# A change to a kernel

A Trainium2 kernel in raw Bass. Each change is traced through the code before it is run; then its result is given, and at the end why.

## The inputs

The reference program's inputs, by name, type and shape:

~~~text
L0_attn_a_hidden_states: float32 [8, 1024, 128]
L0_attn_a_conv_w: float32 [128, 4]
L0_attn_a_Wq: float32 [128, 64]
L0_attn_a_Wk: float32 [128, 64]
L0_attn_a_Wv: float32 [128, 128]
L0_attn_a_Wb: float32 [128, 4]
L0_attn_a_Wg: float32 [128, 128]
L0_attn_a_norm_w: float32 [32]
L0_attn_a_Wo: float32 [128, 128]
L0_attn_b_W_rkv: float32 [128, 384]
L0_attn_b_b_rkv: float32 [384]
L0_attn_b_W_o: float32 [128, 128]
L0_attn_b_b_o: float32 [128]
L0_attn_b_nu_log: float32 [128]
L0_attn_b_gamma_log: float32 [128]
L0_ffn_router_w: float32 [8, 128]
L0_ffn_w_fc: float32 [8, 128, 512]
L0_ffn_b_fc: float32 [8, 512]
L0_ffn_w_proj: float32 [8, 512, 128]
L0_ffn_b_proj: float32 [8, 128]
~~~

## The kernel

This version passes the check below. Parts that the changes do not touch are left out, as marked.

~~~python
from contextlib import ExitStack
import concourse.bass as bass
from concourse import mybir
F32 = mybir.dt.float32
F32R = mybir.dt.float32r
U32 = mybir.dt.uint32
ALU = mybir.AluOpType
ACT = mybir.ActivationFunctionType
AXX = mybir.AxisListType.X
P = 128
D = 128
HEADS = 4
DK = 16
DKP = 32
DV = 32
RH = DV + DK
C = 32
Q = P // C
# ... lines 19 to 23 left out
def bc(ap, axis, n):
    v = ap.unsqueeze(axis)
    shape = list(v.shape)
    shape[axis] = n
    return v.to_broadcast(shape)
class Chain:
    def __init__(self, eng, sem):
        self.eng, self.sem, self.base, self.k = eng, sem, 0, 0
    def mark(self, ins):
        ins.then_inc(self.sem, 1)
        self.k += 1
        return self.k
    def link(self, ins):
        self.mark(ins)
        self.wait()
    def wait(self, k=None):
        self.eng.wait_ge(self.sem, self.base + (self.k if k is None else k))
# ... lines 41 to 46 left out
def hybrid_kernel(nc, ap, out, phases=4):
    assert phases == 4
    B, L, _ = ap["hidden"].shape
    NB = B * L // P
    BPB = L // P
    E, _, HID = ap["w_fc"].shape
    HC = HID // P
    GB = 4
# ... lines 55 to 58 left out
    ROW = D + 2 * E
    TO = D + E
# ... lines 61 to 64 left out
    GPB = BPB // GB
    assert GPB == 2 and B == 2 * Q and L == B * P
    CG = BPB // 2
    NCK = L // C
    NPROJ = 2 * HEADS * DK + 2 * HEADS * DV + HEADS
    KW = HEADS * DK
    KQ, V0, G0, B0 = 2 * HEADS * DK, 2 * HEADS * DK, 2 * HEADS * DK + HEADS * DV, NPROJ - HEADS
    ctx = ExitStack()
    with ctx:
        delta_ctx = ExitStack()
        def sb(name, shape, dt=F32):
            return ctx.enter_context(nc.sbuf_tensor(name, [P] + shape, dt))
        def sb1(name, shape, dt=F32):
            return delta_ctx.enter_context(nc.sbuf_tensor(name, [P] + shape, dt))
        def sem(name):
            return ctx.enter_context(nc.semaphore(name))
        ps = ctx.enter_context(nc.psum_tensor("ps", [P, 8, 512], F32))
        x = sb("x", [NB, D])
        ident = sb("ident", [P])
        head_of = sb("head_of", [2, 1])
        mcol = sb("mcol", [2, P // (2 * DK)])
        m_p = sb("m_p", [C])
        neg_half = sb("neg_half", [NB])
# ... lines 88 to 94 left out
        filler = sb("filler", [GB, ROW])
        ones_row = sb("ones_row", [P])
# ... lines 97 to 103 stand in the diff
        bo_row = sb("bo_row", [D])
        nu_col = sb("nu_col", [1])
# ... lines 106 to 112 left out
        before = sb("before", [P])
        half_br = sb("half_br", [1])
        stats = sb("stats", [BPB, 6])
        mv = sb("mv", [BPB, 2])
        unused = sb("unused", [1])
        pool_unused = sb("pool_unused", [4])
        rstd = sb("rstd", [BPB])
        y = sb("y", [BPB, D])
# ... lines 121 to 126 stand in the diff
        prep_ctx.close()
        yTf = sb("yTf", [L])
# ... lines 129 to 141 left out
        at = sb("at", [2, BPB, E])
        slot = sb("slot", [2, BPB])
# ... lines 144 to 150 stand in the diff
        th = sb1("th", [BPB, HEADS])
        beta = sb1("beta", [BPB, HEADS])
        nbeta = sb1("nbeta", [BPB, HEADS])
        sq = sb1("sq", [BPB, KQ])
        ss = sb1("ss", [BPB, 2 * HEADS])
        rn = sb1("rn", [BPB, 2 * HEADS])
        kn = sb1("kn", [3, BPB, KW])
        qn = sb1("qn", [BPB, KW])
        R = sb1("R", [2, BPB, HEADS, RH])
        kT = sb1("kT", [CG, P])
        qT = sb1("qT", [3, CG, P])
        kqm = sb1("kqm", [CG, 2, 2, P])
        gp = sb1("gp", [3, BPB, HEADS, C])
        n_c = sb1("n_c", [BPB, HEADS, C])
        n_p = sb1("n_p", [C, C])
        t_p = sb1("t_p", [C, C])
        prod_all = sb1("prod", [2 * SUB * SUB])
        prod = prod_all[:, :].rearrange("p (b m l) -> p b m l", b=2, m=SUB)
        prod2 = prod_all[:, :].rearrange("p (m l) -> p m l", m=SUB)
        t_c = sb1("t_c", [BPB, HEADS, C])
        u = sb1("u", [2, BPB, HEADS * DV])
        wk = sb1("wk", [2, 2, KW])
        wT = sb1("wT", [2, CG, P])
        vp = sb1("vp", [2, 2, HEADS * DV])
        S = sb1("S", [2, Q, 2 * DV])
        oq = sb1("oq", [2, 2, HEADS * DV])
        o = sb1("o", [2, BPB, HEADS * DV])
        osq = sb1("osq", [GB, P])
        ro = sb1("ro", [2, GB * HEADS])
        oT = sb1("oT", [GT])
        def flat(v):
            return v.rearrange("p s t -> p (s t)")
        def diagonal_blocks(t, i, what):
            start, dims = {
                "ml": (0, [[C, i], [1, i]]),
                "row": (C * i, [[1, i]]),
                "row out": (i, [[C, i]]),
            }[what]
            return bass.AP(tensor=t[:, :, :].tensor, offset=t[:, :, :].offset + start,
                           ap=[list(t[:, :, :].ap[0]), [SUB * C + SUB, 2]] + dims)
# ... lines 191 to 218 left out
        orow = sb("orow", [2, GB, D])
# ... lines 220 to 222 left out
        rs = (hidf[:, :, :].rearrange("p c g -> p (c g)"),
              ysc[:, :, :, :].rearrange("p a n r -> p (a n r)")[:, 0:2 * L])
        rs = tuple(v.rearrange("p (z n d) -> p z n d", z=2, d=D) for v in rs)
# ... lines 226 to 229 left out
        res = [nc.dram_tensor(f"res{m}", [2 * B * L, D], F32, kind="Internal").ap() for m in range(2)]
        SEMS = {}
        def s(name):
            if name not in SEMS:
                SEMS[name] = sem(name)
# ... lines 235 to 241 stand in the diff
        UW = ((34, 37), (9, 13))
        POST = (28, 1)
        R_VAR, R_RSTD, R_Y, R_T, R_LG, R_CHOOSE, R_TANH, R_RANK, R_WEIGH, R_PLACE = 10, 11, 13, 15, 17, 18, 19, 19, 20, 21
        R_SEND = (24, 28, 32, 36)
        SLOTS = 42
        BK_O, BK_P, BK_B, BK_A = 4, 5, 6, 7
        def route_banks(g):
            return (BK_P,) * 4 if g < B else (0, 1, 2, 3)
# ... lines 250 to 256 stand in the diff
        def prep_in(sp, k):
            e, kind = divmod(k, 2)
            if k >= 2:
                sp.wait_ge(s("p_lo"), k - 1)
            src = ap["w_proj"][e].rearrange("(c p) n -> p c n", p=P) if kind else ap["w_fc"][e]
            dst = raw[:, k % 2, :].rearrange("p (c n) -> p c n", c=HC) if kind else raw[:, k % 2, :]
            sp.dma_start(dst, src).then_inc(s(f"p_in{k % 2}"), 16)
        @block.sync
        def _(sp):
            def load_group(g):
                for r in range(2):
                    for j in range(Q):
                        src = ap["hidden"][Q * r + j, g * P:(g + 1) * P, :].rearrange("(c t) d -> t c d", t=C)
                        sp.dma_start(x_g[rows_of(j), g, :, r, :], src).then_inc(s(f"x_in{g % 2}"), 16)
            load_group(0)
            kw = HEADS * DK
            vw = HEADS * DV
            loads = [
                (conv_w[:, :], ap["conv_w"]),
# ... lines 276 to 283 stand in the diff
            for g in range(1, B):
                sp.wait_ge(s(f"x_in{(g - 1) % 2}"), 16 * B * ((g - 1) // 2 + 1))
# ... lines 286 to 288 left out
            for k in range(N_PREP):
                e, kind = divmod(k, 2)
# ... lines 291 to 300 left out
            def moe_sync(m):
# ... lines 302 to 304 left out
                for e in range(E):
                    end = sp.value_load(end_u[0:1, e:e + 1], min_val=0, max_val=SPARE - GT)
                    sp.dma_start(xs[bass.ds(end, GT), :].rearrange("(p j) c -> p j c", j=GB), filler[:, :, :])\
# ... lines 308 to 351 left out
        def _(pool):
            ch = Chain(pool, s("pool_chain"))
            pool.memset(ident[:, :], 0.0)
            pool.memset(neg_half[:, :], -0.5)
            pool.memset(e_col[:, :], E_CONST)
            pool.memset(ones_row[:, :], 1.0)
            pool.memset(yT[:, 0, :, :, 0:3], 0.0)
            pool.memset(t_p[:, :, :], 0.0)
            ch.link(pool.memset(m_p[:, :], 1.0))
            pool.affine_select(out=ident[:, :], in_=ident[:, :], compare_op=ALU.not_equal, fill=1.0,
                               base=0, pattern=[[-1, P]], channel_multiplier=1)
            t_diag = t_p[:, :, :]
            pool.affine_select(out=t_diag, in_=t_diag, compare_op=ALU.not_equal, fill=1.0,
                               base=0, pattern=[[1, C], [-1, C]], channel_multiplier=0)
# ... lines 366 to 386 left out
            for q in range(Q):
                r = slice(C * q, C * q + C)
                ins = pool.affine_select(out=m_p[r, :], in_=m_p[r, :], compare_op=ALU.is_ge, fill=0.0,
# ... lines 390 to 399 stand in the diff
                    pool.tensor_tensor(rn[:, :, :], ss[:, :, :],
                                       neg_half[:, 0:2 * HEADS * BPB].rearrange("p (n h) -> p n h", n=BPB),
# ... lines 402 to 418 stand in the diff
                    pool.indirect_dma_start(
                        xs[:, :], bass.IndirectOffsetOnAxis(slot_u[:, g % 2, k, n:n + 1], 0),
                        ysc[:, g % 2, n, :], None).then_inc(s(f"moe_sent{g % 2}"), 16)
# ... lines 422 to 427 left out
            pool.wait_ge(s("w_in"), 16 * N_W)
            pool.tensor_tensor(lam[:, 2:3], e_col[:, :], nu_col[:, :], ALU.pow)
            ch.link(pool.tensor_tensor(lam[:, 1:2], nu_col[:, :], ga_col[:, :], ALU.add))
            ch.link(pool.tensor_scalar(lam[:, 2:3], lam[:, 2:3], -1.0, None, ALU.mult))
            ch.link(pool.tensor_tensor(lam[:, 1:2], e_col[:, :], lam[:, 1:2], ALU.pow))
            pool.tensor_scalar(lam[:, 1:2], lam[:, 1:2], -1.0, None, ALU.add)
            pool.tensor_tensor(lam[:, 0:1], e_col[:, :], lam[:, 2:3], ALU.pow)
            pool.tensor_scalar(half_br[:, :], b_rkv[:, 0:1], 0.5, None, ALU.mult).then_inc(s("lam_ready"), 1)
# ... lines 436 to 455 left out
            def moe_pool(m):
                def sm(name):
                    return s(f"moe_{name}")
                for t in range(m * NT, (m + 1) * NT):
                    pool.wait_ge(sm("row"), t + 1)
                    for j in range(GB):
                        pool.indirect_dma_start(
                            res[m][:, :], bass.IndirectOffsetOnAxis(idt[:, t % IR, j:j + 1], 0),
                            orow[:, t % 2, j, :], None, bounds_check=2 * B * L - 1, oob_is_err=False).then_inc(sm(f"put{t % 2}"), 16)
# ... lines 465 to 473 stand in the diff
        def _(ve):
# ... lines 475 to 481 stand in the diff
                carry_wait()
# ... lines 483 to 517 stand in the diff
                    if t == A_NORM + 2 + half:
                        ve.wait_ge(s("d_sq"), g * GPB + half + 1)
                        marks["ss"] = ch.mark(ve.tensor_reduce(ss[:, hb], sq[:, hb].rearrange("p n (h d) -> p n h d", d=DK),
                                                               AXX, ALU.add))
                if t == A_NORM + 4:
                    ch.wait(marks["ss"])
                    ve.tensor_scalar(ss[:, :, :], ss[:, :, :], NORM_MIN_SQ, None, ALU.max).then_inc(s("d_ss"), 1)
                for k, (dst, c0, h0) in enumerate(((kn[:, g % 3], 0, 0), (qn[:, :, :], KW, HEADS))):
                    if t == A_KN + k:
                        ve.wait_ge(s("d_rn"), g + 1)
                        ve.tensor_tensor(dst.rearrange("p n (h d) -> p n h d", d=DK),
                                         kqv[:, :, c0:c0 + KW].rearrange("p n (h d) -> p n h d", d=DK),
                                         bc(rn[:, :, h0:h0 + HEADS], 3, DK), ALU.mult).then_inc(s("d_kn"), 1)
                if t == A_R:
                    ve.tensor_scalar(beta[:, :, :], th[:, :, :], 0.5, 0.5, ALU.mult, ALU.add)
                    marks["beta"] = ch.mark(ve.tensor_scalar(nbeta[:, :, :], th[:, :, :], -0.5, -0.5, ALU.mult, ALU.add))
                for half in range(GPB):
                    hb = slice(half * GB, (half + 1) * GB)
                    if t == A_R + 1 + half:
                        ch.wait(marks["beta"])
                        if g >= 2:
                            ve.wait_ge(s("d_uwp"), (g - 1) * CG)
                        ve.tensor_tensor(R[:, g % 2, hb, :, 0:DV],
                                         kqv[:, hb, V0:V0 + HEADS * DV].rearrange("p n (h d) -> p n h d", d=DV),
                                         bc(beta[:, hb, :], 3, DV), ALU.mult)
                if t == A_R + 3:
                    ve.wait_ge(s("d_kn"), 2 * g + 1)
                    ve.tensor_tensor(R[:, g % 2, :, :, DV:RH], kn[:, g % 3].rearrange("p n (h d) -> p n h d", d=DK),
                                     bc(beta[:, :, :], 3, DK), ALU.mult).then_inc(s("d_R"), 1)
                c, odd = divmod(t - A_GRAM, 2)
                if 0 <= c < CG and not odd:
# ... lines 549 to 551 left out
                    ve.tensor_tensor(n_c[:, both].rearrange("p n (a h) t -> p (n a) h t", h=2), grams[:, :, :, 0],
                                     bc(nbeta[:, both].rearrange("p n (a h) -> p (n a) h", h=2), 3, C), ALU.mult)
                    ve.tensor_tensor(gp[:, g % 3, both].rearrange("p n (a h) t -> p (n a) h t", h=2), grams[:, :, :, 1],
                                     bc(bc(m_p[:, :], 1, 2), 1, 4), ALU.mult).then_inc(s("d_gp"), 1)
            def row_of_inverse(g, t, step):
# ... lines 557 to 560 left out
                if 1 <= i < C and step == 0:
                    if i == 1:
                        ve.wait_ge(s("d_np"), g + 1)
                    else:
                        ch.wait(marks["row"])
# ... lines 566 to 572 left out
                if 1 <= i < C and step == 1:
                    ch.wait(marks["prod"])
# ... lines 575 to 579 left out
            def stage_b(g, t):
                if t == B_TC:
                    ch.wait(marks["row"])
# ... lines 583 to 586 left out
            def stage_c(g, t):
                c, k = divmod(t, C_STEP)
                if c < CG:
                    at = g * CG + c
                    both = slice(2 * c, 2 * c + 2)
                    def by_pair(v):
                        return v.rearrange("p n (a d) -> p (n a) d", d=2 * DV)
                    if k == 1:
                        ve.wait_ge(s("d_ws"), at + 1)
                        ve.wait_ge(s("d_uw"), at + 1)
                        ve.tensor_tensor(by_pair(vp[:, at % 2]), by_pair(u[:, g % 2, both]), ps[:, 0:4, WS0:WS0 + 2 * DV],
                                         ALU.subtract).then_inc(s("d_vp"), 1)
                    if k == 3 and at + 1 < NCK:
                        ve.wait_ge(s("d_kv"), at + 1)
                        for h in range(2):
                            cols = slice(DV * h, DV * h + DV)
                            ins = ve.scalar_tensor_tensor(S[:, (at + 1) % 2, :, cols], ps[:, 0:4, KV0 + DV * h:KV0 + DV * h + DV],
                                                          head_of[:, h, 0:1], S[:, at % 2, :, cols], ALU.mult, ALU.add)
# ... lines 605 to 611 left out
            def post(g, half, t):
                k = t - POST[half]
                blocks = slice(half * GB, (half + 1) * GB)
                gs4 = gs[:, g % 4, blocks, :]
                o4 = o[:, g % 2, blocks, :]
                if k == 1:
                    ve.wait_ge(s("d_osq"), g * GPB + half + 1)
                    ch.link(ve.tensor_reduce(ro[:, half], osq[:, :, :].rearrange("p n (h d) -> p (n h) d", d=DV),
                                             AXX, ALU.add))
# ... lines 621 to 627 stand in the diff
                    ve.wait_ge(s("d_ro"), g * GPB + half + 1)
                    ve.tensor_tensor(o4.rearrange("p n (h d) -> p (n h) d", d=DV),
                                     gs4.rearrange("p n (h d) -> p (n h) d", d=DV),
                                     bc(ro[:, half], 2, DV), ALU.mult).then_inc(s("d_og"), 1)
                if k == 8:
                    ve.wait_ge(s("d_out"), g * GPB + half + 1)
                    xg = x[:, g * BPB + half * GB:g * BPB + (half + 1) * GB, :]
# ... lines 635 to 648 stand in the diff
                for j in range(BPB):
                    ins = ve.max(top[:, j, :], lg[:, j, :])
# ... lines 651 to 653 left out
                k = ch.mark(ins)
                ve.tensor_tensor(dlt[:, :], top[:, :, 1], top[:, :, 0], ALU.subtract).then_inc(s("moe_dlt"), 1)
                ch.wait(k)
                ch.link(ve.tensor_copy(idxf[:, :, :], idx[:, :, 0:2]))
                for k in range(2):
                    ins = ve.tensor_tensor(oh[:, k], bc(iota8[:, :], 1, BPB), bc(idxf[:, :, k], 2, E), ALU.is_equal)
                ch.link(ins)
                ve.tensor_tensor(hit[:, :, :], oh[:, 0], oh[:, 1], ALU.add).then_inc(s("moe_hit"), 1)
# ... lines 662 to 667 stand in the diff
                ch.link(ins)
                ch.mark(ve.tensor_tensor(ysc[:, g % 2, :, D:D + E], ohw[:, 0], ohw[:, 1], ALU.add))
                ch.mark(ve.scalar_tensor_tensor(ysc[:, g % 2, :, TO:TO + E], oh[:, 1], float(B * L),
                                                bc(ids[:, g % B * BPB:(g % B + 1) * BPB], 2, E), ALU.mult, ALU.add))
            def place(g):
# ... lines 673 to 677 left out
                ch.link(ve.tensor_tensor_scan(run[:, g % 2].rearrange("p e n -> p (e n)"),
                                              restart[:, :, :].rearrange("p e n -> p (e n)"),
                                              tot[:, :, :].rearrange("p e n -> p (e n)"), 0.0, ALU.mult, ALU.add))
                ch.link(ve.tensor_tensor(pos[:, :, :], run[:, g % 2], total, ALU.subtract))
                ch.link(ve.tensor_tensor(pos[:, :, :], pos[:, :, :],
                                         ps[:, route_banks(g)[3], 0:BPB * E].rearrange("p (n e) -> p e n", n=BPB), ALU.add))
                ch.link(ve.tensor_tensor(at[:, :, :, :], oh[:, :, :, :],
                                         bc(pos[:, :, :].rearrange("p e n -> p n e"), 1, 2), ALU.mult))
                ch.link(ve.tensor_reduce(slot[:, :, :], at[:, :, :, :], AXX, ALU.add))
                if g >= 2:
                    ve.wait_ge(s(f"moe_sent{g % 2}"), 16 * 2 * BPB * (g // 2))
                ve.tensor_copy(slot_u[:, g % 2], slot[:, :, :]).then_inc(s("moe_slot"), 1)
            def stage_r(g, t):
                if t == R_VAR:
                    if g == 0:
# ... lines 693 to 700 stand in the diff
                    weigh(g)
                if t == R_PLACE:
                    place(g)
            def prep_low(i, t):
                k, left = divmod(t - 2, 5)
                if i in (-2, -1) and left == 0 and 0 <= k < E:
                    k += (i + 2) * E
                    ve.wait_ge(s("p_hi"), k + 1)
                    ve.tensor_tensor(hl[:, 1, :], raw[:, k % 2, :], hl[:, 0, :].bitcast(F32), ALU.subtract)\
                        .then_inc(s("p_lo"), 1)
            ve.wait_ge(s("consts"), 1)
            by_head = ident[:, :].rearrange("p (a h d) -> p h a d", h=2, d=DK)
# ... lines 713 to 737 left out
            def route_vector(m):
                def sm(name):
                    return s(f"moe_{name}")
                def table():
                    last = run[:, 1 - B % 2, :, BPB - 1]
                    ve.tensor_copy(end_u[:, :], last).then_inc(sm("ends"), 1)
                    ch.link(ve.tensor_tensor(n_e[:, :], last, first[:, :], ALU.subtract))
                    ch.link(ve.tensor_tensor(over[:, :, :], bc(steps[:, :], 1, E), bc(n_e[:, :], 2, B * L // GT), ALU.is_lt))
                    ch.link(ve.tensor_reduce(t_e[:, :], over[:, :, :], AXX, ALU.add))
                    ch.link(ve.tensor_tensor_scan(t_end[:, :], ones_row[:, 0:E], t_e[:, :], 0.0, ALU.mult, ALU.add))
                    ch.link(ve.tensor_tensor(t_at[:, :], t_end[:, :], t_e[:, :], ALU.subtract))
                    ve.tensor_tensor(in_e[:, :, :], bc(tiles[:, :], 2, E), bc(t_at[:, :], 1, NT + 1), ALU.is_ge)
                    ve.tensor_tensor(in_f[:, :, :], bc(tiles[:, :], 2, E), bc(t_end[:, :], 1, NT + 1), ALU.is_ge)
                    ch.link(ve.scalar_tensor_tensor(row0[:, :], t_at[:, :], float(-GT), first[:, :], ALU.mult, ALU.add))
                    ch.link(ve.tensor_tensor(in_e[:, :, :], in_e[:, :, :], in_f[:, :, :], ALU.subtract))
                    ch.link(ve.tensor_tensor(in_f[:, :, :], in_e[:, :, :], bc(iota8[:, :], 1, NT + 1), ALU.mult))
                    ch.link(ve.tensor_reduce(tab[:, 1], in_f[:, :, :], AXX, ALU.add))
                    ch.link(ve.tensor_scalar(row0[:, :], row0[:, :], float(-SPARE), None, ALU.add))
                    ch.link(ve.scalar_tensor_tensor(in_f[:, :, :], bc(tiles[:, :], 2, E), float(GT), bc(row0[:, :], 1, NT + 1),
                                                    ALU.mult, ALU.add))
                    ch.link(ve.tensor_tensor(in_f[:, :, :], in_f[:, :, :], in_e[:, :, :], ALU.mult))
                    ch.link(ve.tensor_reduce(tab[:, 0], in_f[:, :, :], AXX, ALU.add))
                    ch.link(ve.tensor_scalar(tab[:, 0], tab[:, 0], float(SPARE), None, ALU.add))
                    ve.tensor_copy(tab_u[:, :, :], tab[:, :, :]).then_inc(sm("tab"), 1)
# ... lines 762 to 768 stand in the diff
                table()
            def moe_vector(m):
                def sm(name):
                    return s(f"moe_{name}")
                def tokens_low(t):
# ... lines 774 to 776 left out
                    ve.tensor_tensor(yTl[:, t % 2, :], ps[:, 4, :], yTh[:, t % 2, :].bitcast(F32), ALU.subtract)\
                        .then_inc(sm("yl"), 1)
                def weights(t):
# ... lines 780 to 784 left out
                    own = bc(bc(wb[:, b, OH:OH + E].bitcast(F32), 1, 2), 1, GB)
                    ch.link(ve.tensor_tensor(wsel[:, :, :, :], xt[:, b, :, D:ROW].rearrange("p j (z e) -> p j z e", z=2),
                                             own, ALU.mult))
                    ch.link(ve.tensor_reduce(wts[:, t % IR], wsel[:, :, :, :], AXX, ALU.add))
                    ve.tensor_copy(idt[:, t % IR, :], wts[:, t % IR, :, 1]).then_inc(sm("wts"), 1)
                def hidden_low(t, c):
# ... lines 791 to 795 left out
                    ve.tensor_tensor(hidl[:, t % 2, c, :], hidf[:, c, :], hidh[:, t % 2, c, :].bitcast(F32), ALU.subtract)\
                        .then_inc(sm("lo"), 1)
                def rows(t):
                    ve.wait_ge(sm("oT2"), t + 1)
                    if t >= 2:
                        ve.wait_ge(sm(f"put{t % 2}"), 16 * GB * puts(t - 1, t % 2))
                    ve.tensor_tensor(orow[:, t % 2], ps[:, 6, :].rearrange("p (j c) -> p j c", j=GB),
                                     bc(wts[:, t % IR, :, 0], 2, D), ALU.mult).then_inc(sm("row"), 1)
# ... lines 804 to 806 left out
                for t in range(t0, t1 + 2):
# ... lines 808 to 810 left out
                    for c in range(HC):
                        if t < t1:
                            hidden_low(t, c)
                        if c == 1 and t >= t0 + 2:
                            rows(t - 2)
# ... lines 816 to 825 left out
            def linrec_vector():
                def residual(b):
                    for half in range(GPB):
                        ve.wait_ge(s("l_out"), b * GPB + half + 1)
                        xg = x[:, bass.ds(b * BPB + half * GB, GB), :]
                        ve.tensor_tensor(xg, xg, ps[:, half, :].rearrange("p (n c) -> p n c", n=GB), ALU.add)\
                            .then_inc(s("l_x"), 1)
                def batch(b, p, first=False, last=False):
                    for half in range(GPB):
                        ve.wait_ge(s("l_k"), b * GPB + half + 1)
                        here = slice(Q * half, Q * half + Q)
                        ins = ve.scalar_tensor_tensor(l_kv[:, here, 1:1 + P],
                                                      ps[:, 4 + 3 * half, :].rearrange("p (q t) -> p q t", t=P),
                                                      b_rkv[:, 2:3], l_k[p][:, here, 1:1 + P], ALU.add, ALU.mult)
                        ins.then_inc(s("l_kv"), 1)
                    ve.wait_ge(s("l_kv"), (b + 1) * GPB)
                    ch.mark(ve.tensor_tensor_scan(flat(l_u1), flat(l_dec), flat(l_kv), 0.0, ALU.mult, ALU.add))
                    ch.mark(ve.tensor_tensor_scan(flat(l_u2), flat(l_dec), flat(l_k[p]), 0.0, ALU.mult, ALU.add))
                    if not first:
# ... lines 845 to 851 stand in the diff
                    ch.mark(ve.tensor_copy(carry[:, :], l_u1[:, :, P]))
                    ch.wait()
                    ve.scalar_tensor_tensor(flat(l_u2), flat(l_k[p]), lam[:, 1:2], flat(l_u2), ALU.mult, ALU.add)\
# ... lines 855 to 862 stand in the diff
                    ve.wait_ge(s("l_r"), b + 1)
                    if not first:
                        ve.wait_ge(s("l_out"), b * GPB)
                    ve.tensor_tensor(l_x.rearrange("p (c q t) -> p c q t", c=CG, t=C),
                                     l_u1[:, :, 1:1 + P].rearrange("p q (c t) -> p c q t", t=C),
                                     l_r[p].rearrange("p (q c t) -> p c q t", c=CG, t=C), ALU.mult).then_inc(s("l_xT"), 1)
                ve.wait_ge(s("lam_ready"), 1)
                ve.memset(l_dec[:, :, 0:1], 0.0)
                ve.memset(l_kv[:, :, 0:1], 0.0)
# ... lines 872 to 879 stand in the diff
                batch(B - 1, 1, last=True)
                residual(B - 1)
# ... lines 882 to 887 left out
        def _(act):
            loads = [
# ... lines 890 to 895 left out
                (bpr_rows[0:E, :], ap["b_proj"]),
            ]
# ... lines 898 to 904 stand in the diff
                        tile = ps[:, BK_A, :].rearrange("p (c j t) -> p c j t", c=CG, j=Q)
                        if g + 1 < B:
                            if g >= 1:
                                act.wait_ge(s("d_conv"), (g - 1) * GPB + r + 1)
                            act.copy(yT[:, (g + 1) % 2, r, :, 0:3], tile[:, CG - 1, :, C - 3:C])
                        if g >= 2:
# ... lines 911 to 921 stand in the diff
                    act.wait_ge(s("d_proj"), g * BPB + n + 1)
                    if n == 0:
# ... lines 924 to 926 left out
                    bank = (BK_A, BK_B)[n % 2]
                    act.copy(kqv[:, n, :], ps[:, bank, 0:G0])
                    act.activation(th[:, n, :], ps[:, bank, B0:NPROJ], ACT.Tanh, scale=0.5)
                    act.activation(gs[:, g % 4, n, :], ps[:, bank, G0:B0], ACT.Silu).then_inc(s("d_kqv"), 1)
                half = t - (A_NORM + 1)
                if 0 <= half < GPB:
                    hb = slice(half * GB, (half + 1) * GB)
                    act.wait_ge(s("d_kqv"), g * BPB + (half + 1) * GB)
                    act.wait_ge(s("d_ss"), g)
                    act.activation(sq[:, hb], kqv[:, hb, 0:KQ], ACT.Square).then_inc(s("d_sq"), 1)
                for z in range(2):
                    if t == A_KQT + 1 + 2 * z:
# ... lines 939 to 942 left out
                        turned = ps[:, BK_A, :].rearrange("p (c t) -> p c t", t=P)
# ... lines 944 to 949 left out
                        for h in range(2):
                            ins = act.activation(kqm[:, :, h, z, :], turned, ACT.Copy, scale=head_of[:, h, 0:1])
                        ins.then_inc(s("d_kqTs"), 1)
            def applied(g, c):
# ... lines 954 to 958 left out
                uw = ps[:, BK_B, 0:2 * HEADS * RH].rearrange("p (n h d) -> p n h d", n=2, h=HEADS)
                act.copy(wk[:, c % 2].rearrange("p n (h d) -> p n h d", h=HEADS), uw[:, :, :, DV:RH])
                act.copy(u[:, g % 2, 2 * c:2 * c + 2].rearrange("p n (h d) -> p n h d", h=HEADS), uw[:, :, :, 0:DV])\
# ... lines 962 to 965 left out
            def stage_c(g, t):
                c, k = divmod(t, C_STEP)
                if c < CG and k == 1:
# ... lines 969 to 972 left out
                    act.copy(oq[:, at % 2].rearrange("p n (a d) -> p (n a) d", d=2 * DV), ps[:, 0:4, QS0:QS0 + 2 * DV])\
# ... lines 974 to 980 left out
            def post(g, half, t):
# ... lines 982 to 984 left out
                    act.wait_ge(s("d_oss"), g * GPB + half)
                    act.activation(osq[:, :, :], o[:, g % 2, half * GB:(half + 1) * GB, :], ACT.Square).then_inc(s("d_osq"), 1)
# ... lines 987 to 992 stand in the diff
                    act.copy(yTf[:, half * GT:(half + 1) * GT], ps[:, route_banks(g)[half], :]).then_inc(s("moe_yf"), 1)
            def route_tanh(g):
# ... lines 995 to 1000 stand in the diff
                    route_tanh(g)
            def prep_high(i, t):
                k, left = divmod(t - 2, 5)
# ... lines 1004 to 1009 left out
            for i in range(-3, B + 1):
                for t in range(SLOTS):
# ... lines 1012 to 1026 left out
                    if i == -3 and t == L_T + GPB:
                        act.wait_ge(s("setup_T"), 1)
                        act.copy(routerT[:, :], ps[:, 0, 0:E])
                        act.wait_ge(s("fillers"), 1)
                        act.copy(cst[:, :, 0:HC], ps[:, 0, 128:128 + E * HC].rearrange("p (e c) -> p e c", e=E))
# ... lines 1032 to 1037 stand in the diff
                def sm(name):
                    return s(f"moe_{name}")
# ... lines 1040 to 1044 left out
                def hidden(t, c):
# ... lines 1046 to 1051 left out
                    ins = act.activation(hidf[:, c, :], ps[:, c, :], ACT.Gelu_apprx_tanh, bias=b_col)
                    if c < 2:
                        ins = act.activation(hidh[:, t % 2, c, :], ps[:, c, :], ACT.Gelu_apprx_tanh, bias=b_col)
                    ins.then_inc(sm("hf"), 1)
                def outputs(t):
# ... lines 1057 to 1059 left out
                    act.activation(out_t[:, t % 2, :], ps[:, 5, :], ACT.Identity, bias=wb[:, t % XB, BP:BP + 1].bitcast(F32))\
# ... lines 1061 to 1063 left out
                for t in range(t0, t1 + 1):
# ... lines 1065 to 1068 left out
                            hidden(t, c)
                    if t > t0:
# ... lines 1071 to 1077 stand in the diff
                                 ps[:, half, :].rearrange("p (c j t) -> p c j t", c=CG, t=C)).then_inc(s("l_yT"), 1)
                    for half in range(GPB):
                        hs = slice(half * GT, half * GT + GT)
                        act.wait_ge(s("l_rkv"), b * GPB + half + 1)
                        if half == 0 and not (type(b) is int and b < 2):
                            act.wait_ge(s("l_xT"), b)
                        act.activation(l_k[p][:, Q * half:Q * half + Q, 1:1 + P],
                                       ps[:, 3 + 3 * half, :].rearrange("p (q t) -> p q t", t=P),
                                       ACT.Exp, bias=b_rkv[:, 1:2]).then_inc(s("l_k"), 1)
                        act.activation(l_r[p][:, hs], ps[:, 2 + 3 * half, :], ACT.Tanh, bias=half_br[:, :], scale=0.5)\
# ... lines 1088 to 1100 stand in the diff
        @block.tensor
        def _(pe):
            pe.wait_ge(s("consts"), 1)
            def stage_l(g, t):
                r = t - L_T
                if 0 <= r < 2:
                    for c in range(CG):
                        n = 2 * c + r
                        pe.wait_ge(s("d_y"), g * BPB + n + 1)
                        pe.wait_ge(s("d_yT"), g * GPB + r)
# ... lines 1111 to 1116 stand in the diff
                    pe.wait_ge(s("d_h"), g * GPB + n % 2 + 1)
                    bank = (BK_A, BK_B)[n % 2]
                    if n >= 2:
                        pe.wait_ge(s("d_kqv"), g * BPB + n - 1)
                    if n == 0:
                        pe.wait_ge(s("d_kqTs"), 2 * g)
# ... lines 1123 to 1126 left out
                for z in range(2):
                    if t == A_KQT + 2 * z:
                        src = (kn[:, g % 3], qn[:, :, :])[z]
                        pe.wait_ge(s("d_kn"), 2 * g + z + 1)
                        pe.wait_ge(s("d_yT"), min(g + 2, B) * GPB)
                        pe.wait_ge(s("d_kqTs"), 2 * g + z)
                        for c in range(CG):
                            ins = pe.transpose(ps[:, BK_A, c * P:(c + 1) * P],
                                               src[:, 2 * c:2 * c + 2, :].rearrange("p n d -> p (n d)"), ident[:, :])
                        ins.then_inc(s("d_kqT"), 1)
                c, odd = divmod(t - A_GRAM, 2)
                if 0 <= c < CG and not odd:
                    pe.wait_ge(s("d_kqTs"), 2 * g + 2)
# ... lines 1140 to 1142 left out
                    for j in range(Q):
# ... lines 1144 to 1148 left out
            def apply(g, late, t):
                for k in range(2):
                    c = 2 * late + k
                    at = g * CG + c
                    if t == UW[late][k]:
# ... lines 1154 to 1156 left out
                        pe.wait_ge(s("d_kqv"), min(g + 2 + late, B) * BPB)
                        for n in range(2):
                            for h in range(HEADS):
                                k0 = (n * HEADS + h) * RH
# ... lines 1161 to 1224 left out
            def route_turn(g):
                for half in range(GPB):
# ... lines 1227 to 1231 left out
                    for j in range(GB):
                        n = half * GB + j
                        pe.wait_ge(s("moe_y"), g * BPB + n + 1)
# ... lines 1235 to 1259 left out
            for i in range(-3, B + 1):
                for t in range(SLOTS):
# ... lines 1262 to 1275 left out
                    if i == -3 and t == L_T + GPB:
                        pe.wait_ge(s("w_in"), 16 * N_W)
# ... lines 1278 to 1340 left out
            def linrec_tensor():
                def front(b):
                    for half in range(GPB):
                        if not (type(b) is int and b < 2):
                            pe.wait_ge(s("l_x"), (b - 1) * GPB + half + 1)
                        for j in range(CG):
                            n = 2 * j + half
                            pe.wait_ge(s("l_y"), b * BPB + n + 1)
# ... lines 1349 to 1401 left out
~~~

## The check

Each version is built for the chip and then run in the instruction-level simulator with its race detector on. The run must end, and the outputs must be finite and agree with the reference within bounds. A version can fail by a data race, a semaphore race, a deadlock, NaN or inf, wrong values, a read of memory that it has not written, or a refusal by the build. The simulator fills memory that was never written with NaN and refuses most reads of bytes that still belong to an earlier tile.

## Change 1, to the kernel above

~~~diff
--- before.py
+++ after.py
@@ -97,7 +97,8 @@
         conv_w = sb("conv_w", [4])
         w_all = sb("w_all", [NPROJ])
         wo = sb("wo", [D])
-        normw = sb("normw", [DV])
+        norm_col = sb("norm_col", [1])
+        tap = sb("tap", [4, P])
         w_rkv = sb("w_rkv", [3 * D])
         b_rkv = sb("b_rkv", [3])
         w_o = sb("w_o", [D])
@@ -121,6 +122,8 @@
         r_stats = sb("r_stats", [BPB, 6])
         r_mv = sb("r_mv", [BPB, 2])
         r_rstd = sb("r_rstd", [BPB])
+        shift = sb("shift", [BPB])
+        r_shift = sb("r_shift", [BPB])
         prep_ctx = ExitStack()
         raw = prep_ctx.enter_context(nc.sbuf_tensor("raw", [P, 2, HID], F32))
         hl = prep_ctx.enter_context(nc.sbuf_tensor("hl", [P, 2, HID], F32R))
@@ -144,7 +147,6 @@
         slot_u = sb("slot_u", [2, 2, BPB], U32)
         ysc = sb("ysc", [2, BPB, ROW])
         yT = sb1("yT", [2, 2, Q, 3 + P])
-        hT = sb1("hT", [2, Q, P])
         hS = sb1("hS", [CG, 2, Q, C])
         kqv = sb1("kqv", [BPB, G0])
         gs = sb1("gs", [4, BPB, HEADS * DV])
@@ -235,7 +237,7 @@
             return SEMS[name]
         block = ctx.enter_context(nc.Block())
         x_g = x[:, :, :].rearrange("p (g c r) d -> p g c r d", c=CG, r=2)
-        L_VAR, L_RSTD, L_Y, L_T, L_CONV = 1, 2, 4, 9, 32
+        L_VAR, L_RSTD, L_Y, L_T, L_CONV = 1, 2, 4, 9, (28, 32)
         A_PROJ, A_NORM, A_KN, A_R, A_KQT, A_GRAM = 0, 8, 20, 22, 26, 33
         B_INV, B_TC = 1, 32
         C_STEP = 10
@@ -250,7 +252,7 @@
         WS0, QS0, KV0 = 0, 2 * DV, 0
         def rows_of(k):
             return slice(C * k, C * k + C)
-        N_W = 17
+        N_W = 20
         N_PREP = 2 * E
         def puts(t, p):
             return (t + 1 - p) // 2
@@ -276,8 +278,8 @@
                 (w_all[:, 0:kw], ap["Wk"]), (w_all[:, kw:2 * kw], ap["Wq"]),
                 (w_all[:, V0:V0 + vw], ap["Wv"]), (w_all[:, G0:G0 + vw], ap["Wg"]),
                 (w_all[:, B0:NPROJ], ap["Wb"]), (wo[:, :], ap["Wo"]),
-                (normw[:, :], ap["norm_w"].partition_broadcast(P)),
             ]
+            loads += [(norm_col[DV * h:DV * h + DV, :], ap["norm_w"].rearrange("(p a) -> p a", a=1)) for h in range(HEADS)]
             with nc.allow_non_contiguous_dma(reason="a few hundred 4-byte elements, once"):
                 for dst, src in loads:
                     sp.dma_start(dst, src).then_inc(s("w_in"), 16)
@@ -390,10 +392,13 @@
                                          base=0, pattern=[[1, C]], channel_multiplier=-1)
             ch.link(ins)
             ch.eng.sem_inc(s("consts"), 1)
+            def power(rstd, shift):
+                ch.link(pool.tensor_tensor(rstd[:, :], rstd[:, :], neg_half[:, 0:BPB], ALU.pow))
+                return pool.tensor_tensor(shift[:, :], shift[:, :], rstd[:, :], ALU.mult)
             def stage_l(g, t):
                 if t == L_RSTD:
                     pool.wait_ge(s("d_var"), g + 1)
-                    pool.tensor_tensor(rstd[:, :], rstd[:, :], neg_half[:, 0:BPB], ALU.pow).then_inc(s("d_rstd"), 1)
+                    power(rstd, shift).then_inc(s("d_rstd"), 1)
             def stage_a(g, t):
                 if t == A_NORM + 5:
                     pool.wait_ge(s("d_ss"), g + 1)
@@ -402,17 +407,13 @@
                                        ALU.pow).then_inc(s("d_rn"), 1)
             def post(g, half, t):
                 k = t - POST[half]
-                if k == 0:
-                    gs4 = gs[:, g % 4, half * GB:(half + 1) * GB, :].rearrange("p n (h d) -> p (n h) d", d=DV)
-                    pool.wait_ge(s("d_kqv"), (g + 1) * BPB)
-                    pool.tensor_tensor(gs4, gs4, bc(normw[:, :], 1, GB * HEADS), ALU.mult).then_inc(s("d_gw"), 1)
                 if k == 2:
                     pool.wait_ge(s("d_oss"), g * GPB + half + 1)
                     pool.tensor_tensor(ro[:, half], ro[:, half], neg_half[:, 0:GB * HEADS], ALU.pow)\
                         .then_inc(s("d_ro"), 1)
             def route_power(g):
                 pool.wait_ge(s("moe_var"), g + 1)
-                pool.tensor_tensor(r_rstd[:, :], r_rstd[:, :], neg_half[:, 0:BPB], ALU.pow).then_inc(s("moe_rstd"), 1)
+                power(r_rstd, r_shift).then_inc(s("moe_rstd"), 1)
             def send(g, n):
                 pool.wait_ge(s("moe_slot"), g + 1)
                 for k in range(2):
@@ -465,9 +466,9 @@
             moe_pool(0)
             pool.memset(l_const[:, 1:2], 0.5)
             pool.memset(l_const[:, 0:1], 1e-6).then_inc(s("l_consts"), 1)
-            with pool.Fori(0, B) as b:
+            for b in range(B):
                 pool.wait_ge(s("l_var"), b + 1)
-                pool.tensor_tensor(rstd[:, :], rstd[:, :], neg_half[:, 0:BPB], ALU.pow).then_inc(s("l_rstd"), 1)
+                power(rstd, shift).then_inc(s("l_rstd"), 1)
             route_pool(1)
             moe_pool(1)
         @block.vector
@@ -475,7 +476,8 @@
             ch = Chain(ve, s("ve_chain"))
             def carry_wait():
                 ve.memset(unused[:, :], 0.0)
-            def variances(n0, nb, var_sem, stats=stats, mv=mv, rstd=rstd):
+            def variances(n0, nb, var_sem, y_sem, y_at, stats=stats, mv=mv, rstd=rstd, shift=shift):
+                ve.wait_ge(s(y_sem), y_at)
                 for j in range(nb):
                     ins = ve.bn_stats(stats[:, j, :], x[:, bass.ds(n0 + j, 1), :].rearrange("p a c -> p (a c)"))
                 ch.link(ins)
@@ -483,35 +485,18 @@
                 for j in range(nb):
                     ins = ve.bn_aggr(mv[:, j, :], stats[:, j, :])
                 ch.link(ins)
+                ve.tensor_scalar(shift[:, 0:nb], mv[:, 0:nb, 0], -1.0, None, ALU.mult)
                 ve.tensor_scalar(rstd[:, 0:nb], mv[:, 0:nb, 1], LN_EPS, None, ALU.add).then_inc(s(var_sem), 1)
-            def normalise(n0, nb, rstd_sem, rstd_at, y_sem):
-                ve.wait_ge(s(rstd_sem), rstd_at)
-                for j in range(nb):
-                    ve.tensor_scalar(y[:, j, :], x[:, bass.ds(n0 + j, 1), :].rearrange("p a c -> p (a c)"),
-                                     mv[:, j, 0:1], rstd[:, j:j + 1], ALU.subtract, ALU.mult).then_inc(s(y_sem), 1)
             marks = {}
             def stage_l(g, t):
                 if t == L_VAR:
                     ve.wait_ge(s(f"x_in{g % 2}"), 16 * B * (g // 2 + 1))
-                    variances(g * BPB, BPB, "d_var")
-                if t == L_Y:
-                    normalise(g * BPB, BPB, "d_rstd", g + 1, "d_y")
-                r, k = divmod(t - L_CONV, 4)
-                if 0 <= r < 2:
-                    cv = hT[:, r]
-                    src = yT[:, g % 2, r, :, k:k + P]
-                    if k == 0:
-                        if g == 0 and r == 0:
-                            ve.wait_ge(s("w_in"), 16 * N_W)
-                        ve.wait_ge(s("d_yT"), g * GPB + GPB)
-                        marks["conv"] = ch.mark(ve.tensor_scalar(cv, src, conv_w[:, 0:1], None, ALU.mult))
-                    else:
-                        ch.wait(marks["conv"])
-                        ins = ve.scalar_tensor_tensor(cv, src, conv_w[:, k:k + 1], cv, ALU.mult, ALU.add)
-                        if k < 3:
-                            marks["conv"] = ch.mark(ins)
-                        else:
-                            ins.then_inc(s("d_conv"), 1)
+                    variances(g * BPB, BPB, "d_var", "d_y", g * BPB)
+                if g == 0 and t == L_T:
+                    ve.wait_ge(s("w_in"), 16 * N_W)
+                    for k in range(4):
+                        ve.tensor_scalar(tap[:, k], ident[:, :], conv_w[:, k:k + 1], None, ALU.mult)
+                    ve.tensor_scalar(wo[:, :], wo[:, :], norm_col[:, 0:1], None, ALU.mult).then_inc(s("taps"), 1)
             def stage_a(g, t):
                 for half in range(GPB):
                     hb = slice(half * GB, (half + 1) * GB)
@@ -621,7 +606,6 @@
                     ve.tensor_scalar(ro[:, half], ro[:, half], 1.0 / DV, RMS_EPS, ALU.mult, ALU.add)\
                         .then_inc(s("d_oss"), 1)
                 if k == 3:
-                    ve.wait_ge(s("d_gw"), g * GPB + half + 1)
                     marks["gs"] = ch.mark(ve.tensor_tensor(gs4, gs4, o4, ALU.mult))
                 if k == 5:
                     ch.wait(marks["gs"])
@@ -635,14 +619,7 @@
                     ve.tensor_tensor(xg, xg, ps[:, BK_P, :].rearrange("p (n c) -> p n c", n=GB), ALU.add)\
                         .then_inc(s("d_x"), 1)
             def route_variances(g):
-                variances(g % B * BPB, BPB, "moe_var", r_stats, r_mv, r_rstd)
-            def normal(g):
-                ve.wait_ge(s("moe_rstd"), g + 1)
-                if g >= 2:
-                    ve.wait_ge(s(f"moe_sent{g % 2}"), 16 * 2 * BPB * (g // 2))
-                for j in range(BPB):
-                    ve.tensor_scalar(ysc[:, g % 2, j, 0:D], x[:, g % B * BPB + j, :], r_mv[:, j, 0:1], r_rstd[:, j:j + 1],
-                                     ALU.subtract, ALU.mult).then_inc(s("moe_y"), 1)
+                variances(g % B * BPB, BPB, "moe_var", "moe_y", g * BPB, r_stats, r_mv, r_rstd, r_shift)
             def choose(g):
                 ve.wait_ge(s("moe_lg"), g + 1)
                 ch.link(ve.tensor_copy(lg[:, :, :], ps[:, route_banks(g)[2], 0:BPB * E].rearrange("p (n e) -> p n e", n=BPB)))
@@ -662,6 +639,8 @@
             def weigh(g):
                 ve.wait_ge(s("moe_tanh"), g + 1)
                 ve.tensor_scalar(w12[:, 0, :], tnh[:, :], -0.5, 0.5, ALU.mult, ALU.add)
+                if g >= 2:
+                    ve.wait_ge(s(f"moe_sent{g % 2}"), 16 * 2 * BPB * (g // 2))
                 ch.link(ve.tensor_scalar(w12[:, 1, :], tnh[:, :], 0.5, 0.5, ALU.mult, ALU.add))
                 for k in range(2):
                     ins = ve.tensor_tensor(ohw[:, k], oh[:, k], bc(w12[:, k, :], 2, E), ALU.mult)
@@ -693,8 +672,6 @@
                         ve.wait_ge(s("p_out"), 16 * N_PREP)
                     ve.wait_ge(s("d_x"), (g + 1) * GPB)
                     route_variances(g)
-                if t == R_Y:
-                    normal(g)
                 if t == R_CHOOSE:
                     choose(g)
                 if t == R_WEIGH:
@@ -762,7 +739,6 @@
                 if m == 1:
                     for g in range(B, 2 * B):
                         route_variances(g)
-                        normal(g)
                         choose(g)
                         weigh(g)
                         place(g)
@@ -845,7 +821,7 @@
                         residual(b - 1)
                     if not last:
                         add_results(b + 1)
-                        variances((b + 1) * BPB, BPB, "l_var")
+                        variances((b + 1) * BPB, BPB, "l_var", "l_y", (b + 1) * BPB)
                     ch.wait()
                     if not last:
                         ch.mark(ve.tensor_copy(l_k[1 - p][:, :, 0:1], l_u2[:, :, P:P + 1]))
@@ -855,8 +831,6 @@
                         .then_inc(s("l_den"), 1)
                     ch.link(ve.scalar_tensor_tensor(flat(l_u1), flat(l_kv), lam[:, 1:2], flat(l_u1), ALU.mult, ALU.add))
                     ch.mark(ve.tensor_copy(l_kv[:, :, 0], carry[:, :]))
-                    if not last:
-                        normalise((b + 1) * BPB, BPB, "l_rstd", b + 2, "l_y")
                     ve.wait_ge(s("l_eps"), b + 1)
                     ch.link(ve.reciprocal(flat(l_u2), flat(l_u2)))
                     ch.link(ve.tensor_tensor(flat(l_u1), flat(l_u1), flat(l_u2), ALU.mult))
@@ -872,8 +846,7 @@
                 ve.memset(l_k[0][:, :, 0:1], 0.0)
                 ch.link(ve.tensor_copy(l_dec[:, :, 1:1 + P], lam[:, 0:1].unsqueeze(2).to_broadcast([P, B, P])))
                 add_results(0)
-                variances(0, BPB, "l_var")
-                normalise(0, BPB, "l_rstd", 1, "l_y")
+                variances(0, BPB, "l_var", "l_y", 0)
                 batch(0, 0, first=True)
                 for b in range(1, B - 1):
                     batch(b, b % 2)
@@ -898,7 +871,14 @@
             with nc.allow_non_contiguous_dma(reason="a few hundred 4-byte elements, once"):
                 for dst, src in loads:
                     act.dma_start(dst, src).then_inc(s("w_in"), 16)
+            def normalise(n0, out_of, rstd, shift, y_sem):
+                for j in range(BPB):
+                    act.activation(out_of(j), x[:, n0 + j, :], ACT.Identity, bias=shift[:, j:j + 1], scale=rstd[:, j:j + 1])\
+                        .then_inc(s(y_sem), 1)
             def stage_l(g, t):
+                if t == L_Y:
+                    act.wait_ge(s("d_rstd"), g + 1)
+                    normalise(g * BPB, lambda j: y[:, j, :], rstd, shift, "d_y")
                 for r in range(2):
                     if t == L_T + r:
                         act.wait_ge(s("d_T"), g * GPB + r + 1)
@@ -911,11 +891,11 @@
                             act.wait_ge(s("d_conv"), (g - 2) * GPB + r + 1)
                         act.copy(yT[:, g % 2, r, :, 3:3 + P].rearrange("p j (c t) -> p c j t", t=C), tile)\
                             .then_inc(s("d_yT"), 1)
-                    if t == L_CONV + 4 * r + 4:
+                    if t == L_CONV[r]:
                         act.wait_ge(s("d_conv"), g * GPB + r + 1)
                         act.wait_ge(s("d_proj"), g * BPB)
                         act.activation(hS[:, :, r].rearrange("p c j t -> p j c t"),
-                                       hT[:, r].rearrange("p j (c t) -> p j c t", t=C), ACT.Silu).then_inc(s("d_h"), 1)
+                                       ps[:, BK_A, :].rearrange("p (j c t) -> p j c t", j=Q, t=C), ACT.Silu).then_inc(s("d_h"), 1)
             def stage_a(g, t):
                 n = t - A_PROJ
                 if 0 <= n < BPB:
@@ -987,6 +967,11 @@
                 if k == 6:
                     act.wait_ge(s("d_oT"), g * GPB + half + 1)
                     act.copy(oT[:, :], ps[:, BK_P, :]).then_inc(s("d_oTs"), 1)
+            def route_rows(g):
+                act.wait_ge(s("moe_rstd"), g + 1)
+                if g >= 2:
+                    act.wait_ge(s(f"moe_sent{g % 2}"), 16 * 2 * BPB * (g // 2))
+                normalise(g % B * BPB, lambda j: ysc[:, g % 2, j, 0:D], r_rstd, r_shift, "moe_y")
             def route_turned(g):
                 for half in range(GPB):
                     act.wait_ge(s("moe_yT"), g * GPB + half + 1)
@@ -995,6 +980,8 @@
                 act.wait_ge(s("moe_dlt"), g + 1)
                 act.activation(tnh[:, :], dlt[:, :], ACT.Tanh, scale=0.5).then_inc(s("moe_tanh"), 1)
             def stage_r(g, t):
+                if t == R_Y:
+                    route_rows(g)
                 if t == R_T:
                     route_turned(g)
                 if t == R_TANH:
@@ -1032,6 +1019,7 @@
                         act.copy(cst[:, :, HC], ps[:, 0, 256:256 + E]).then_inc(s("setup_sb"), 1)
             def route_scalar(m):
                 for g in range(m * B, (m + 1) * B):
+                    route_rows(g)
                     route_turned(g)
                     route_tanh(g)
             def moe_scalar(m):
@@ -1071,7 +1059,10 @@
                         outputs(t - 1)
             moe_scalar(0)
             def linrec_scalar():
-                def batch(b, p):
+                def rows(b):
+                    act.wait_ge(s("l_rstd"), b + 1)
+                    normalise(b * BPB, lambda j: y[:, j, :], rstd, shift, "l_y")
+                def batch(b, p, last):
                     for half in range(GPB):
                         act.wait_ge(s("l_T"), b * GPB + half + 1)
                         act.copy(l_yT[:, half * GT:(half + 1) * GT].rearrange("p (j c t) -> p c j t", j=Q, t=C),
@@ -1088,13 +1079,15 @@
                             .then_inc(s("l_t"), 1)
                     act.wait_ge(s("l_t"), (b + 1) * GPB)
                     act.activation(l_r[p], l_r[p], ACT.Identity, bias=l_const[:, 1:2], scale=0.5).then_inc(s("l_r"), 1)
+                    if not last:
+                        rows(b + 1)
                     act.wait_ge(s("l_den"), b + 1)
                     act.activation(flat(l_u2), flat(l_u2), ACT.Identity, bias=l_const[:, 0:1]).then_inc(s("l_eps"), 1)
                 act.wait_ge(s("l_consts"), 1)
                 act.sem_inc(s("l_xT"), 1)
-                batch(0, 0)
-                for b in range(1, B):
-                    batch(b, b % 2)
+                rows(0)
+                for b in range(B):
+                    batch(b, b % 2, b == B - 1)
             linrec_scalar()
             route_scalar(1)
             moe_scalar(1)
@@ -1111,6 +1104,16 @@
                         pe.wait_ge(s("d_kqv"), g * BPB)
                         ins = pe.transpose(ps[:, BK_A, c * P:(c + 1) * P], y[:, n, :], ident[:, :])
                     ins.then_inc(s("d_T"), 1)
+                for r in range(2):
+                    if t == L_CONV[r]:
+                        pe.wait_ge(s("taps"), 1)
+                        pe.wait_ge(s("d_yT"), g * GPB + GPB)
+                        pe.wait_ge(s("d_kqTs"), 2 * g)
+                        pe.wait_ge(s("d_h"), g * GPB + r)
+                        for k in range(4):
+                            ins = pe.matmul(ps[:, BK_A, :].rearrange("p (j t) -> p j t", j=Q), tap[:, k, :],
+                                            yT[:, g % 2, r, :, k:k + P], start=k == 0, stop=k == 3)
+                        ins.then_inc(s("d_conv"), 1)
             def stage_a(g, t):
                 n = t - A_PROJ
                 if 0 <= n < BPB:
~~~

### Trace

1. Hunks in order.
- Buffers: `normw` goes; `norm_col` [1], `tap` [4, P], `shift` and `r_shift` [BPB] come; `hT` goes.
- `L_CONV` becomes the pair `(28, 32)`; `N_W` goes from 17 to 20.
- Sync: the `normw` load is replaced by four `norm_col` loads on `w_in`.
- Pool: `power` raises `rstd` and multiplies `shift` by it; the gating by `normw` and `d_gw` go; the `Fori` is unrolled.
- Vector: `variances` waits on a y semaphore and writes `shift`; `normalise`, the four-tap convolution and `normal` go; `tap` and scaled `wo` are made and signalled by `taps`; `weigh` takes over the `moe_sent` wait.
- Scalar: `normalise` by activation into `y` and `ysc`; `hS` now reads `ps[:, BK_A, :]` at `t == L_CONV[r]`; `route_rows` and linrec `rows` are added.
- Tensor: four matmuls per r into bank `BK_A` = 7, incrementing `d_conv`.

2. Loads. Does 20 match? The list loses one entry and gains `HEADS` = 4, so 17 - 1 + 4 = 20. Each `norm_col[DV*h:DV*h+DV]` receives DV values on 32 partitions, and 4 * 32 = 128 covers every partition. The vector engine waits `16 * N_W` before it reads `conv_w`, `wo` and `norm_col`. Consistent.

3. `shift` and `rstd`. The vector engine writes `shift`, then `rstd` with the `var_sem` increment; its queue is strict FIFO. Pool's `power` links the pow before the product that reads `rstd`, and the product carries `d_rstd`. For g=0 the y wait is 0, for g=1 it is 8, for g=7 it is 56; those are the scalar reads of the previous batch, so the overwrite is held back. Value: x*rstd - mean*rstd, the same normalisation. No fault.

4. `y` rewritten by the scalar engine at t=4. The readers are the transposes of the previous batch, and the same scalar stream earlier waited `d_T` up to `(g-1)*GPB + 2`. In linrec, `rows(b + 1)` follows the `l_T` waits of b. Both are ordered.

5. `ysc`. `route_rows` waits `moe_sent{g % 2}` at 16*2*8*(g//2) before columns 0:D; `weigh` waits the same before columns from D on. At g=2 that is 256, exactly the 16 sends of g=0; more cannot come until `moe_slot` of g=2, which is later. Order holds.

6. Linrec cycle? Scalar `rows(b + 1)` waits `l_rstd` at b+2, which needs vector `variances(b + 1)`. That sits before the vector's `l_den` and `l_eps` lines and needs `l_y` at (b+1)*8, given by `rows(b)`. For b=0: `rows(0)` supplies 8 and the variance of batch 1 passes. The tensor engine's order of `l_out` is in lines left out; no printed line makes a cycle here.

7. Convolution operands. `tap[:, k]` is ident times a per-partition `conv_w` column, a diagonal; moving data are `yT[..., k:k + P]`, 4*128 = 512 fp32, one bank. start at k=0 clears the written bits, k=1..3 accumulate: this follows the Trainium skill's PSUM page, where the first matmul of a group clears and the rest add. Legal and numerically the old sum.

8. Who else uses bank 7, and in which slot? `A_KQT` is 26, so the transposes of z=0 and z=1 go to `BK_A` at t = 26 and 28. The scalar engine drains them at `t == A_KQT + 1 + 2 * z`, t = 27 and 29, each incrementing `d_kqTs` once. The new convolution runs at t=28 for r=0, with `pe.wait_ge(s("d_kqTs"), 2 * g)`. Which A batch shares that trip with L batch g?

9. Offset, since the calls are left out. L's transposes wait `d_kqv` at `g * BPB`, so the projections of A batch g-1, issued by the same tensor stream at t 0..7, must precede: L(g) is no earlier than A(g-1)'s trip. A's kqT waits `d_yT` at `min(g + 2, B) * GPB`, which needs L(g+1) transposes already issued: L(g+1) is no later than A(g)'s trip. Together L(g) runs in the trip of A(g-1), for g = 1..7. For g=0 the wait is 0 and passes.

10. First trip with both: L g=1, A g=0. Slot 26: tensor transposes z=0; slot 27: scalar drains, `d_kqTs` = 1. Slot 28, tensor: the convolution r=0 waits `d_kqTs` >= 2. The value 2 comes only from the z=1 drain, which the scalar engine issues at slot 29.

11. Scalar engine at slot 28: `if t == L_CONV[r]` with r=0 executes `act.wait_ge(s("d_conv"), g * GPB + r + 1)`, that is 3. After L g=0, `d_conv` is 2. The third increment is on the convolution that is waiting for `d_kqTs` 2. The scalar stream is in program order, so slot 29's drain is behind this wait.

12. Can the order inside slot 28 save it? If the tensor engine calls `stage_l` first, its wait for 2 stands before its own z=1 transposes: stuck at once. If `stage_a` comes first, z=1 is transposed and `d_kqT` rises, but the scalar engine is still held at slot 28 by `d_conv` >= 3. In both orders tensor waits for scalar slot 29 and scalar slot 28 waits for tensor. No other printed line increments `d_kqTs` or `d_conv`. The cycle is closed.

13. For r=1, slot 32: both drains are behind it and `d_h` at 2g+1 comes from slot 28, so that half alone would be in order. Bank reuse after it: projection n=0 of the next trip waits `d_h`, so the bank is drained first.

14. Removed `d_gw`: no printed wait on it is left. `wo` scaled: the tensor engine waits `taps` at the first convolution, before any printed use of the output weights is reached. Nothing fails here.

15. Weighing: the arithmetic, the new operands and the buffer reuse hold on the printed lines. One fault is certain on every schedule: the scalar engine's slot 28 against its own slot 29, through the tensor engine's `d_kqTs` wait, at L batch 1. L batch 0 would pass and the run would then be expected to stop with instructions waiting on each other. No race or wrong value is met before it. The call lines are unseen; their offset step 9 fixes from the waits.

Verdict before the run: it deadlocks (chance of passing: 5 in 100).

### Result

The version failed with a data race.

~~~text
PsumBankConflict: PSUM bank conflict (core 0): Activation READ(ps) and the earlier PE WRITE(ps) both use PSUM bank 7, partitions 0-31, and nothing orders them: the earlier instruction is PE instruction #20 and engine Activation is only synchronized with PE instructions through #19.
Prior Instruction I-14186 :  PE Matmult wait:S[d_kqTs]>=0 out=[dt.float32@ps_set+3584:[[4096, 128], [1, 388]]] in=[dt.float32@w_all_set:[[388, 128], [1, 388]], dt.float32@hS_set:[[1024, 128], [1, 128]]] start_tensor_calc=True stop_tensor_calc=True tile_size=(128, 128) tile_position=(0, 0)  update:S[d_proj]++1
Current Instruction I-10971 : ACT Activation wait:S[d_proj]>=0 out=[dt.float32@hS_set+128:[[1024, 128], [32, 4], [256, 4], [1, 32]]] in=[dt.float32@ps_set+3584:[[4096, 128], [1, 512]], 0, 1, 0] func=ActivationFunctionType.Silu  update:S[d_h]++1
~~~

## Trying a fix

The current instruction writes `hS` at 128, so it is the Silu of batch 0, r=1, draining the convolution from bank 7 (ps offset 3584 = 7*512). The prior one is projection n=0 of batch 0, writing that bank. Its printed wait, `g * GPB + n % 2 + 1`, asks `d_h` for 1, given by r=0; the move of the convolution into `BK_A` made that too little. It must ask for both halves, so step 13 errs. The Gram product at slot 33 waits only on `d_kqTs`; it likely uses bank 7 and needs the same guard. Steps 10 to 12 hold: at slot 28 r=0 closes a cycle with the drain at slot 29, so r=0 must come after it, at slot 30. Waiting in the tensor stream orders bank reuse without another bank.

~~~diff
--- before.py
+++ after.py
@@ -238,5 +238,5 @@
         block = ctx.enter_context(nc.Block())
         x_g = x[:, :, :].rearrange("p (g c r) d -> p g c r d", c=CG, r=2)
-        L_VAR, L_RSTD, L_Y, L_T, L_CONV = 1, 2, 4, 9, (28, 32)
+        L_VAR, L_RSTD, L_Y, L_T, L_CONV = 1, 2, 4, 9, (30, 32)
         A_PROJ, A_NORM, A_KN, A_R, A_KQT, A_GRAM = 0, 8, 20, 22, 26, 33
         B_INV, B_TC = 1, 32
@@ -1118,5 +1118,5 @@
                 n = t - A_PROJ
                 if 0 <= n < BPB:
-                    pe.wait_ge(s("d_h"), g * GPB + n % 2 + 1)
+                    pe.wait_ge(s("d_h"), (g + 1) * GPB)
                     bank = (BK_A, BK_B)[n % 2]
                     if n >= 2:
@@ -1141,4 +1141,5 @@
                 if 0 <= c < CG and not odd:
                     pe.wait_ge(s("d_kqTs"), 2 * g + 2)
+                    pe.wait_ge(s("d_h"), min(g + 2, B) * GPB)
                     pe.wait_ge(s("d_gp"), g * CG + c)
                     if g >= 2 and c == 0:
~~~

Projection n=0 now waits for both Silu reads of its batch. The Gram wait asks for batch g+1, whose second read stands at slot 32, before slot 33; `min` caps it at 16, the total. Slot 30 follows the z=1 drain at slot 29. The risk is the order of calls inside slot 30 and the unseen waits and banks of left-out lines; a later fault in the new `ysc` or linear recurrence code could also have been hidden. Chance of passing: 72 in 100.

The patched version passed the check.

The run confirms the patch under the simulator; it was not run on a chip. The `d_h` wait of the projections cures the race, and slot 30 stands behind the drain at slot 29. No hunk was run alone, so the cycle is borne out by the printed lines only. The fix text says that the Gram product waits only on `d_kqTs`; the patch's own context also shows a wait on `d_gp`, which printed lines raise only after the vector engine's Gram reads, so it does not cover the r=1 Silu. The added Gram wait rests on a guess that left-out lines use bank 7. If they do, the first Gram product needs the wait; if they do not, it only gives up the overlap of that product with the r=1 Silu. The printed lines do not decide this.

## Why change 1 failed

The deciding rule comes from the message, and the Trainium skill's PSUM page agrees: a TensorE write and a ScalarE read of one bank and quadrant need ordering. The r=1 convolution had already waited for `d_h` at `g * GPB + r` on the same engine, so the old wait of projection n=0 added nothing. `d_conv` orders the Silu only after the convolution.

Before the change the Silu read `hT` in SBUF, so no convolution result lay in the bank, and projection n needed only half n % 2 of `hS`.

The second rule is that of steps 10 to 12: in streams that run in program order, a wait must not stand before an instruction that the awaited increment needs.

On a chip they can collide with wrong data, or the projection can overwrite columns 0 to 387 before Silu reads them.

The trace in hindsight. Step 13 went wrong: "projection n=0 of the next trip waits `d_h`, so the bank is drained first." The value was never computed. For g=0, n=0 it is 1, and the r=1 Silu brings `d_h` to 2.

Step 15 therefore also erred in "No race or wrong value is met before it": the projection at slot 0 of A batch 0 precedes slot 28 of that trip. Its "buffer reuse hold on the printed lines" and "L batch 0 would pass" fail for the same reason.

The cycle of steps 10 to 12 agrees with the printed lines, but the failing run stopped earlier, so no run showed it. The patched version does not have it: `L_CONV` = (30, 32) puts the r=0 convolution after the drain at slot 29.

To carry over. When a result moves from SBUF into a PSUM bank that another matmul also writes, compute the semaphore values that the next writer's engine has waited for by then and check that at least one of them covers the last read of that bank, not just the half of the data that the writer consumes.
